# A change to a kernel

A Trainium2 kernel in raw Bass. Each change is traced through the code before it is run; then its result is given, and at the end why.

## The inputs

From the reference program:

~~~python
kernel_name = 'mk_gnn_resnorm_d4_gnn_r16_b71bc1'
~~~

The reference program's inputs, by name, type and shape:

~~~text
x: float32 [6250, 128]
src: int32 [106250]
dst: int32 [106250]
L0_gnn_lin_w: float32 [128, 128]
L0_gnn_lin_b: float32 [128]
L0_gnn_weight: float32 [3, 128, 128]
L0_gnn_w_ih: float32 [384, 128]
L0_gnn_w_hh: float32 [384, 128]
L0_gnn_b_ih: float32 [384]
L0_gnn_b_hh: float32 [384]
L1_gnn_hyperedge_weight: float32 [6250]
L1_gnn_W: float32 [128, 128]
L1_gnn_b: float32 [128]
L1_gnn_gamma: float32 [128]
L1_gnn_beta: float32 [128]
L2_gnn_kernel: float32 [128, 128]
L2_gnn_kernel1: float32 [128, 128]
L2_gnn_kernel2: float32 [128, 128]
L2_gnn_gamma: float32 [128]
L2_gnn_beta: float32 [128]
L3_gnn_We1: float32 [256, 128]
L3_gnn_be1: float32 [128]
L3_gnn_We2: float32 [128, 128]
L3_gnn_be2: float32 [128]
L3_gnn_Wn1: float32 [256, 128]
L3_gnn_bn1: float32 [128]
L3_gnn_Wn2: float32 [128, 128]
L3_gnn_bn2: float32 [128]
~~~

## The kernel

This version passes the check below. Parts that the changes do not touch are left out, as marked.

~~~python
import math
from contextlib import ExitStack
import concourse.bass as bass
from concourse import mybir
F32 = mybir.dt.float32
F32R = mybir.dt.float32r
F16 = mybir.dt.float16
BF16 = mybir.dt.bfloat16
I32 = mybir.dt.int32
I16 = mybir.dt.int16
U8 = mybir.dt.uint8
ALU = mybir.AluOpType
ACT = mybir.ActivationFunctionType
AX_X = mybir.AxisListType.X
P = 128
N = 6250
E = 106250
NB = (N + P - 1) // P
NBP = 52
NP = NBP * P
CB = 2
CN = CB * P
NODE_ITERS = NP // (2 * CN)
NC = 2 * NODE_ITERS
EC = 832
E_FULL = E // EC
CH = 8
T = -(-((E + NB * (P - 1)) // P) // (2 * CH)) * 2 * CH
PASS_ITERS = T // (2 * CH)
TP = T + 2 * CH
assert TP == -(-T // P) * P
W = 132
SC = 16
EDGE_TILES = P * EC // P
PAD_NODE = NB * P
NODE_BITS = 13
TG = -(-T // P)
MASKB = 128
ST = 250
# ... lines 40 to 46 stand in the diff
assert (E - 1) // RUN <= NP - EXT
GROUPS = 13
GW = NP // GROUPS
KT = 4
TURNS = NBP // KT
TW = KT * GW
ROW = NBP * GW
CELLS = GROUPS * P * ROW
assert CELLS % GW == 0 and CELLS & (1 << 17) - 1 == 0 and P * EC < 1 << 17
RING = 4
SL = 8
SLW = EC // SL
SLE = P * SLW
# ... lines 60 to 66 stand in the diff
EDGE_PASS = 6
FLIPPED = 4
LOW = 12
PARTS = 3
PW = P + 1
PROW = PARTS * PW + 1
DX = EXT_BLOCKS * P
class Count:
    def __init__(self, sem, base):
        self.sem, self.base = sem, base
def wait(eng, sem, value):
    if isinstance(value, int) and value <= 0:
        return
    if isinstance(sem, Count):
        eng.wait_ge(sem.sem, value + sem.base)
    else:
        eng.wait_ge(sem, value)
def turns(eng, count, body, peeled=1):
    for i in range(peeled):
        body(i)
    with eng.Fori(peeled, count) as i:
        body(i)
def gnn(nc, d):
    ctx = ExitStack()
    with ctx:
        def sb(name, shape, dt=F32):
            return ctx.enter_context(nc.sbuf_tensor(name, shape, dt))
        def sem(name):
            return ctx.enter_context(nc.semaphore(name))
        def dram(name, shape, dt=F32):
            return nc.dram_tensor(name, shape, dt, kind="Internal").ap()
        def sb_as(name, other, shape, dt=F32):
            with nc.sbuf_tensor(other, [shape[0], math.prod(shape[1:])], F32R) as t:
                pass
            return t, sb(name, shape, dt)
        lower_r, x_nm = sb_as("x_nm", "lower_r", [P, NBP, P])
        x_fm = sb("x_fm", [P, NP])
        acc = sb("acc", [P, NBP * W])
        stage_r, stage = sb_as("stage", "stage_r", [P, NBP * W])
        tiles_r, big = sb_as("big", "tiles_r", [P, 2 * NP])
        gather_idx = sb("gather_idx", [P, TP], I32)
        local = sb("local", [P, TP])
        block_of = sb("block_of", [P, T], I16)
        cell_at = sb("cell_at", [P, EC], I32)
        cell_val = sb("cell_val", [P, EC], F16)
        rows_r, rows = sb_as("rows", "rows_r", [P, 2 * CH, W])
        onehot = sb("onehot", [P, 2 * CH, P])
        idx_ring = sb("idx_ring", [P, 2 * SC], I32)
        val_ring = sb("val_ring", [P, 2 * SC], I32)
        w_late = sb("w_late", [P, 10 * P])
        w_hh = sb("w_hh", [P, 3 * P])
        w_lin = sb("w_lin", [P, P])
        w_hyper = sb("w_hyper", [P, P])
        ident = sb("ident", [P, P])
        ident_h = sb("ident_h", [P, P], BF16)
        ones = sb("ones", [P, P])
        iota = sb("iota", [P, P])
        lower = sb("lower", [P, P])
        sel_blocks = sb("sel_blocks", [P, P])
        step_down = sb("step_down", [P, P])
        tile_iota = sb("tile_iota", [P, TP], F16)
        cols = sb("cols", [P, 24])
        small = sb("small", [P, 6, NBP])
        hyper_w = sb("hyper_w", [P, NBP])
        mv = sb("mv", [P, NBP, 2])
        mv_chunk = sb("mv_chunk", [P, 2, CB, 2])
        bst = sb("bst", [P, NST, 6])
        bmv = sb("bmv", [P, 2])
        st6 = sb("st6", [P, 2, CB, 6])
        row0 = sb("row0", [1, P])
        ext_f = sb("ext_f", [P, 40 + 3 * SL])
        ext_i = sb("ext_i", [P, 24 + 2 * SL], I32)
        slab_f = sb("slab_f", [P, 6, SL])
        group_f = sb("group_f", [P, 2, GROUPS + 3])
        need = sb("need", [P, GROUPS + 3], I32)
        ext_val = sb("ext_val", [P, EXT_BLOCKS], F16)
        ps = ctx.enter_context(nc.psum_tensor("ps", [P, 8, 512], F32))
        acc_nm = acc[:, :].rearrange("p (b w) -> p b w", w=W)
        stage_nm = stage[:, :].rearrange("p (b w) -> p b w", w=W)
        stage_rows = stage[:, 0:NP].rearrange("p (b f) -> p b f", f=P)
        upper_rows = stage_r[:, 0:NP].rearrange("p (b f) -> p b f", f=P)
        lower_rows = lower_r[:, :].rearrange("p (b f) -> p b f", f=P)
        parts = big[:, 0:NBP * PROW // 2].bitcast(BF16).rearrange("p (b w) -> p b w", w=PROW)
        w_comb = w_late[:, 0:9 * P].rearrange("p (l m) -> p l m", l=3)
        w_att = w_late[:, 0:3 * P]
        w_e1 = w_late[:, 3 * P:5 * P]
        w_e2 = w_late[:, 5 * P:6 * P]
        w_n1 = w_late[:, 6 * P:8 * P]
        w_n2 = w_late[:, 8 * P:9 * P]
        be1_rows = w_late[:, 9 * P:10 * P]
        bn2_rows = w_late[:, 0:P]
        S8 = 858
        edge_a = [acc[:, k * S8:(k + 1) * S8] for k in range(8)]
        edge_b = [big[:, k * S8:(k + 1) * S8] for k in range(6)]
        dst_e, src_e, next_e, int_a, int_b, packed = [edge_a[k][:, 0:EC].bitcast(I32) for k in range(6)]
        bins = edge_a[6][:, 0:EC]
        slot_addr = edge_a[7][:, 0:EC].bitcast(I32)
        ee, ones_row, scan, prod, pos0 = [edge_b[k][:, 0:EC] for k in range(5)]
        mask = edge_b[5][:, 0:EC // 4].bitcast(U8)
        KEYS = SLW + HALO
        keyx = stage[:, NBP * W - SL * KEYS:NBP * W].rearrange("p (s c) -> p s c", s=SL)
# ... lines 168 to 174 stand in the diff
        h = tail + 4 * (EQ_W // 2)
        count_b, base = big[:, h:h + MASKB], big[:, h + MASKB:h + 2 * MASKB]
        tiny = big[:, h + 2 * MASKB:h + 2 * MASKB + 24]
        tiny_i = big[:, h + 2 * MASKB + 24:h + 2 * MASKB + 32].bitcast(I32)
        assert h + 2 * MASKB + 32 <= 2 * NP and EQ_W % 2 == 0
        diag = scan[:, 0:MASKB]
        def slabs(t):
            return t.rearrange("p (s c) -> p s c", s=SL)
        def slab(n):
            return slice(n * SLW, (n + 1) * SLW)
        edge_x = slabs(edge_a[0][:, 0:EC + SL].bitcast(I32))
        dst_s = edge_a[1][:, 0:EC].bitcast(I32)
        assert EC + SL <= S8
        src_s = edge_a[2][:, 0:EC].bitcast(I32)
        ahead = edge_a[3][:, 0:EC]
        place = edge_a[4][:, 0:EC]
        chunk = edge_a[5][:, 0:EC].bitcast(I32)
        col_v = edge_a[6][:, 0:EC].bitcast(I32)
        first = edge_a[7][:, 0:EC]
        extra_n, extra = edge_b[4][:, 0:EC], edge_b[5][:, 0:EC]
        tile_ge = big[:, NP + 6 * CN:NP + 6 * CN + TP]
        pair_rows, pair_a, pair_b = [acc[:, 4 * EC + k * TP:4 * EC + (k + 1) * TP].bitcast(I32)
                                     .rearrange("p (g e) -> p g e", g=TG) for k in range(3)]
        pair_f = big[:, NP + 6 * CN + TP:NP + 6 * CN + 2 * TP].rearrange("p (g e) -> p g e", g=TG)
        pair_src = big[:, tail + TP:tail + 2 * TP].rearrange("p (g e) -> p g e", g=TG)
        blk0_h = big[:, tail:tail + EC // 2].bitcast(F16)
        mask_h = [edge_b[2 + s][:, 0:EC // 2].bitcast(F16) for s in range(2)]
        assert 4 * EC + 3 * TP <= NBP * W and 6 * CN + 2 * TP <= 14 * CN and 2 * TP <= 4 * (EQ_W // 2)
        pair_idx = sb("pair_idx", [P, TG], I32)
        pair_blk = sb("pair_blk", [P, TG])
        flag = sb("flag", [P, 1], I32)
        real_block = sb("real_block", [P, 1])
        raw_w = stage[:, 0:10 * P].rearrange("p (m f) -> p m f", f=P)
        tr_w = stage[:, 10 * P:16 * P].rearrange("p (m f) -> p m f", f=P)
        carry_row = stage[0:1, 16 * P:16 * P + SL * P + 1]
        assert 16 * P + SL * P + 1 <= NBP * W - SL * KEYS
        last_run, carried, extras, extra_base, extra_ends = [slab_f[:, k, :] for k in range(5)]
        carry_in = onehot[0:1, 0:SL, :].rearrange("p t e -> p (t e)")
        back = onehot[:, SL:SL + 2 * len(BACK), :]
        rows_flat = rows[:, :, :].rearrange("p t w -> p (t w)")
        onehot_flat = onehot[:, :, :].rearrange("p t e -> p (t e)")
        zeros_h = rows_flat.bitcast(F16)[:, 0:TW]
        zeros_b = rows_flat.bitcast(BF16)[:, 0:GW]
        tile32 = [big[:, s * TW:(s + 1) * TW] for s in range(3)] + [rows_flat[:, 0:TW]]
        tile_r = [tiles_r[:, s * TW:(s + 1) * TW] for s in range(3)] + [rows_r[:, 0:TW]]
        raw_on = [onehot_flat.bitcast(F16)[:, s * TW:(s + 1) * TW] for s in range(2)]
        raw_big = raw_on + [big[:, tail + s * TW // 2:tail + (s + 1) * TW // 2].bitcast(F16) for s in range(2)]
        raw_att = raw_on + [x_fm[:, s * TW // 2:(s + 1) * TW // 2].bitcast(F16) for s in range(2)]
        assert 3 * TW <= NP and 2 * CH * W >= TW and tail + TW <= 2 * NP
        assert NBP * PROW // 2 <= tail
        ext_cut = big[:, NP:NP + DX]
        edges = dram("edges", (P * EC, 1), I32)
        edges_half = dram("edges_half", (P * EC, 1), I32)
        adj_t = dram("adj_t", (CELLS + P * EC, 1), F16)
# ... lines 229 to 240 left out
        def S(name):
            if name not in made:
                made[name] = sem(name)
            return made[name]
        row_landed = [Count(S(name), 16 * EC // 2) for name in ("at_written0", "at_written1")] + \
# ... lines 246 to 278 left out
        def tile_blocks(eng, c, which="block"):
# ... lines 280 to 472 left out
        def matrix_pe(p, pe):
            w, mode = WIDTHS[p], MODES[p]
            def body(n, g, first_turn, i):
                wait(pe, S("group_out"), groups_before(p) + n - 1 + LOOPED * i)
                for t in range(TURNS):
# ... lines 478 to 480 left out
                    for m in range(KT):
# ... lines 482 to 510 left out
                        tile, moving, width = (raw_tile(p, s), parts, PARTS * PW) if mode == "parts" else \
                            (tile32[s], stage_nm, w)
                        tile = tile[:, m * GW:(m + 1) * GW]
                        for j in range(1 if n == 0 and k >= NB else KT):
                            last = nc.tensor.matmul(psum_nm(p, n, j, width), tile[:, j * P:(j + 1) * P], moving[:, k, 0:width],
# ... lines 516 to 624 left out
        def edge_pe(pe):
            def body(i):
                for h in range(2):
# ... lines 628 to 649 left out
                    for g, tiles in groups(P):
                        wait(pe, S("added"), CH * (c - 2) + tiles[-1] + 1)
# ... lines 652 to 657 left out
        def edge_dve(dve):
# ... lines 659 to 667 left out
            def body(i):
                for h in range(2):
# ... lines 670 to 672 left out
                    for u in range(CH):
# ... lines 674 to 676 left out
                        wait(dve, S("added"), CH * c + u)
                        nc.vector.tensor_tensor(dst, psum_sum(h, u, P), dst, ALU.add).then_inc(S("added"), 1)
# ... lines 679 to 718 left out
        def stats_dve(dve, c, s, sem, added):
# ... lines 720 to 722 left out
            wait(dve, added, c + 1)
# ... lines 724 to 796 left out
            return t[:, bass.ds(i * 2 * CB, 2 * CB), 0:w]
        def split_act(p, act, source, w, ready):
            def first(i):
                ready(i)
                act.sem_inc(S("act_held"), 1)
                nc.scalar.copy(four(part(0), i, w), four(source, i, w)).then_inc(S("split_upper"), 1)
            def second(i):
                wait(act, Q("split_rest", p - 3), i + 1)
                act.sem_inc(S("act_held"), 1)
                nc.scalar.copy(four(part(1), i, w), four(stage_nm, i, w)).then_inc(S("split_middle"), 1)
            turns(act, NODE_ITERS, first)
            turns(act, NODE_ITERS, second)
        def split_dve(p, dve, source, w):
            def first(i):
                wait(dve, Q("split_upper", p - 3), i + 1)
                hold(dve)
                rest(four(stage_nm, i, w), four(source, i, w), four(part(0), i, w)).then_inc(S("split_rest"), 1)
            def second(i):
                wait(dve, Q("split_middle", p - 3), i + 1)
                hold(dve)
                rest(four(part(2), i, w), four(stage_nm, i, w), four(part(1), i, w))
            turns(dve, NODE_ITERS, first)
            turns(dve, NODE_ITERS, second)
        @block.sync
        def _(sp):
            sp.wait_ge(S("padded"), 3)
            for view, name, off in ((dst_e, "dst", 0), (src_e, "src", 0), (next_e, "dst", 1)):
                full = E_FULL * EC + off
                sp.dma_start(view[0:E_FULL, :], d[name][off:full].rearrange("(p c) -> p c", c=EC))\
                    .then_inc(S("edges_in"), 16)
                sp.dma_start(view[E_FULL:E_FULL + 1, 0:E - full], d[name][full:E].rearrange("(p c) -> p c", p=1))\
                    .then_inc(S("edges_in"), 16)
            sp.dma_start(raw_w[:, 0, :], d["L0_gnn_lin_w"]).then_inc(S("weights_in"), 16)
            sp.dma_start(raw_w[:, 1:4, :], d["L0_gnn_w_ih"].rearrange("(m p) f -> p m f", p=P)).then_inc(S("weights_in"), 16)
            sp.dma_start(raw_w[:, 4:7, :], d["L0_gnn_w_hh"].rearrange("(m p) f -> p m f", p=P)).then_inc(S("weights_in"), 16)
            sp.dma_start(raw_w[:, 7:10, :], d["L0_gnn_weight"].rearrange("m p f -> p m f")).then_inc(S("weights_in"), 16)
            sp.dma_start(w_hyper[:, :], d["L1_gnn_W"]).then_inc(S("weights_in"), 16)
            sp.wait_ge(S("packed_ready"), 1)
            sp.dma_start(edges.rearrange("(p c) a -> p (c a)", c=EC), packed).then_inc(S("edges_stored"), 16)
            for j, ap in ((LIN_B, d["L0_gnn_lin_b"]), (13, d["L0_gnn_b_ih"][0:P]), (14, d["L0_gnn_b_ih"][P:2 * P]),
                          (B_IN, d["L0_gnn_b_ih"][2 * P:3 * P]), (15, d["L0_gnn_b_hh"][0:P]),
                          (16, d["L0_gnn_b_hh"][P:2 * P]), (B_HN, d["L0_gnn_b_hh"][2 * P:3 * P]),
                          (HY_B, d["L1_gnn_b"]), (HY_G, d["L1_gnn_gamma"]), (HY_BE, d["L1_gnn_beta"]),
                          (AT_G, d["L2_gnn_gamma"]), (AT_BE, d["L2_gnn_beta"]), (N1_B, d["L3_gnn_bn1"])):
                sp.dma_start(col(j), vec(ap)).then_inc(S("vectors_in"), 16)
            sp.dma_start(col(E2_B), vec(d["L3_gnn_be2"])).then_inc(S("vectors_in"), 16)
            sp.wait_ge(S("edges_sorted"), 1)
            in_order = edges.rearrange("(s p c) a -> p s (c a)", s=SL, c=SLW)
            sp.dma_start(edge_x[:, :, 1:SLW + 1], in_order).then_inc(S("ordered_in"), 16)
            sp.dma_start(edge_x[1:P, :, 0:1], in_order[0:P - 1, :, SLW - 1:SLW], allow_slow_non_contiguous=True)\
                .then_inc(S("ordered_in"), 16)
            sp.dma_start(edge_x[0:1, 1:SL, 0:1], in_order[P - 1:P, 0:SL - 1, SLW - 1:SLW], allow_slow_non_contiguous=True)\
                .then_inc(S("ordered_in"), 16)
# ... lines 850 to 859 stand in the diff
            full = NB - 1
            sp.wait_ge(S("padded"), 5)
            sp.dma_start(hyper_w[:, 0:full], d["L1_gnn_hyperedge_weight"][0:full * P].rearrange("(b p) -> p b", p=P),
                         allow_slow_non_contiguous=True).then_inc(S("hyper_in"), 16)
            sp.dma_start(hyper_w[0:N - full * P, full:NB], vec(d["L1_gnn_hyperedge_weight"][full * P:N]))\
                .then_inc(S("hyper_in"), 16)
            sp.wait_ge(S("ext_stored"), 16 * SL)
            sp.dma_start(ext_i[:, 0:EXT_BLOCKS], ext_node[0:DX, :].rearrange("(k p) a -> p (k a)", p=P),
                         allow_slow_non_contiguous=True).then_inc(S("ext_in"), 16)
            sp.wait_ge(S("hyper_in"), 32)
            end_stage(sp, nc.sync)
            for p in range(GRU_LAYERS):
                matrix_sp(p, sp) if p else first_sp(sp)
                end_stage(sp, nc.sync)
                if p == GRU_LAYERS - 1:
                    sp.wait_ge(S("padded"), 6)
                    x_in(sp)
                end_stage(sp, nc.sync)
            for ap, src in ((w_att[:, 0:P], d["L2_gnn_kernel"]), (w_att[:, P:2 * P], d["L2_gnn_kernel1"]),
                            (w_att[:, 2 * P:3 * P], d["L2_gnn_kernel2"]),
                            (w_e1[:, 0:P], d["L3_gnn_We1"][0:P, :]), (w_e1[:, P:2 * P], d["L3_gnn_We1"][P:2 * P, :]),
                            (w_e2, d["L3_gnn_We2"]), (w_n1[:, 0:P], d["L3_gnn_Wn1"][0:P, :]),
                            (w_n1[:, P:2 * P], d["L3_gnn_Wn1"][P:2 * P, :]), (w_n2, d["L3_gnn_Wn2"]),
                            (be1_rows, d["L3_gnn_be1"].rearrange("(a n) -> a n", a=1).to_broadcast([P, P]))):
                sp.dma_start(ap, src).then_inc(S("sp_moved"), 16)
            sp.wait_ge(S("sp_moved"), 16 * 10)
            end_stage(sp, nc.sync)
            matrix_sp(3, sp)
            end_stage(sp, nc.sync)
            sp.wait_ge(S("degree_ready"), 1)
            sp.dma_start(degree_row.rearrange("(b p) a -> p (b a)", p=P), small[:, 4, :],
                         allow_slow_non_contiguous=True).then_inc(S("sp_moved"), 16)
            sp.wait_ge(S("sp_moved"), 16 * 11)
            end_stage(sp, nc.sync)
            matrix_sp(4, sp)
            end_stage(sp, nc.sync)
            end_stage(sp, nc.sync)
            end_stage(sp, nc.sync)
            end_stage(sp, nc.sync)
            end_stage(sp, nc.sync)
            end_stage(sp, nc.sync)
            matrix_sp(5, sp)
            end_stage(sp, nc.sync)
            sp.dma_start(bn2_rows, d["L3_gnn_bn2"].rearrange("(a n) -> a n", a=1).to_broadcast([P, P]))\
                .then_inc(S("sp_moved"), 16)
            sp.wait_ge(S("sp_moved"), 16 * 12)
            end_stage(sp, nc.sync)
            end_stage(sp, nc.sync)
            def edge_out(i):
                sp.wait_ge(S("p_staged"), 2 * i + 2)
                sp.dma_start(table[bass.ds(i * 2 * CN, 2 * CN), :].rearrange("(b p) f -> p b f", p=P),
                             stage_rows[:, bass.ds(i * 2 * CB, 2 * CB), :]).then_inc(S("sp_moved"), 16)
            turns(sp, NODE_ITERS, edge_out)
# ... lines 913 to 928 left out
        def _(pool):
            nc.gpsimd.memset(rows[:, :, :], 0.0).then_inc(S("consts"), 1)
            step = Steps(pool, "const_steps", 0)
            step(nc.gpsimd.iota(slabs(ee), pattern=[[SLE, SL], [1, SLW]], base=0, channel_multiplier=SLW,
# ... lines 933 to 935 left out
            for far in range(1, len(BACK) + 1):
                for n, base_at in ((far - 1, far), (len(BACK) + far - 1, far - P)):
                    step(nc.gpsimd.affine_select(out=back[:, n, :], in_=ident[:, :], compare_op=ALU.not_equal, fill=1.0,
# ... lines 939 to 941 left out
            step(nc.gpsimd.tensor_copy(ident_h[:, :], ident[:, :]))
# ... lines 943 to 966 left out
            with pool.If(pool.value_load(flag[0:1, 0:1], min_val=0, max_val=E)):
                for r, out in enumerate((edges_half, edges)):
                    pool.wait_ge(S("addr_ready"), r + 1)
                    def scatter(i, r=r, out=out):
                        turn = EC // SC * r + i
# ... lines 972 to 980 left out
                    with pool.Fori(0, EC // SC) as i:
                        scatter(i)
                    if r == 0:
                        nc.gpsimd.dma_start(packed, edges_half.rearrange("(p c) a -> p (c a)", c=EC))\
# ... lines 985 to 993 left out
            def zeroed(at):
                pool.wait_ge(S("zeroed"), pool.value_load(need[0:1, at:at + 1], min_val=1, max_val=len(ZEROED)))
                pool.sem_inc(rows_opened, 1)
            def slab_written(n):
                pool.wait_ge(S(f"at_written{n % 2}"), 16 * SLW * (n // 2 + 1))
                pool.sem_inc(S("slab_done"), 1)
            for n in range(SL):
# ... lines 1001 to 1016 left out
                for c in range(SLW):
                    if n and c == SC:
                        slab_written(n - 1)
                    scatter_cells(adj_t, cell_at, f"at_written{n % 2}", n * SLW + c)
# ... lines 1021 to 1025 left out
        def _(act):
# ... lines 1027 to 1036 left out
            act.wait_ge(S("halo_in"), 32 * len(BACK))
# ... lines 1038 to 1220 left out
                        p_rows(c - 1, 1 - s)
            turns(act, NODE_ITERS, edge_halves)
            p_rows(NC - 1, 1)
            end_stage(act, nc.scalar)
            edge_act(act)
            end_stage(act, nc.scalar)
            def node_mlp(i):
                for s in range(2):
                    c = 2 * i + s
                    act.wait_ge(S("hid_ready"), c + 1)
                    wait(act, S("mesh_ready"), c - 1)
                    nc.scalar.activation(tmp(1, s), ps[:, 2 + s, 0:CN], ACT.Relu, bias=col(N1_B)).then_inc(S("hid_copied"), 1)
            turns(act, NODE_ITERS, node_mlp)
            end_stage(act, nc.scalar)
            norm_act(3, act)
            end_stage(act, nc.scalar)
        @block.tensor
        def _(pe):
            pe.wait_ge(S("consts"), 2)
            pe.wait_ge(S("sums_asked"), 1)
            nc.tensor.matmul(ps[:, 7, 0:1], ones[:, :], tiny[:, 0:1], start=True, stop=True).then_inc(S("sums_given"), 1)
            pe.wait_ge(S("flag_ready"), 1)
            with pe.If(pe.value_load(flag[0:1, 0:1], min_val=0, max_val=E)):
                for r in range(2):
                    pe.wait_ge(S("sort_asked"), 3 * r + 1)
                    nc.tensor.matmul(ps[:, 6, 0:1], count_b, ones[:, 0:1], start=True, stop=True)\
                        .then_inc(S("sort_given"), 1)
                    pe.wait_ge(S("sort_asked"), 3 * r + 2)
                    nc.tensor.matmul(ps[:, 6, 1:2], lower[:, :], tiny[:, 1:2], start=True, stop=True)\
                        .then_inc(S("sort_given"), 1)
                    pe.wait_ge(S("sort_asked"), 3 * r + 3)
                    nc.tensor.matmul(ps[:, 5, 0:MASKB], lower[:, :], count_b, start=True, stop=False)
                    nc.tensor.matmul(ps[:, 5, 0:MASKB], ones[:, :], diag, start=False, stop=True)\
                        .then_inc(S("sort_given"), 1)
            pe.wait_ge(S("weights_in"), 80)
            for j in range(10):
                last = nc.tensor.transpose(ps[:, j // 4, (j % 4) * P:(j % 4 + 1) * P], raw_w[:, j, :], ident[:, :])
            last.then_inc(S("w_given"), 1)
            pe.wait_ge(S("sums_asked"), 2)
            for n in range(SL):
                last = nc.tensor.matmul(ps[0:1, 5 + n // 4, (n % 4) * P:(n % 4 + 1) * P], slabs(scan)[:, n, SLW - 1:SLW],
                                        ident[:, :], start=True, stop=True)
            last.then_inc(S("sums_given"), 1)
            pe.wait_ge(S("sums_asked"), 3)
            for n in range(SL):
                last = nc.tensor.matmul(ps[:, 7, n:n + 1], carry_row[:, n * P:(n + 1) * P], ones[0:1, 0:1],
                                        start=True, stop=True)
            last.then_inc(S("sums_given"), 1)
            pe.wait_ge(S("w_taken"), 1)
            for l in range(GRU_LAYERS):
                last = nc.tensor.matmul(ps[:, 1 + l, 0:3 * P], tr_w[:, 3 + l, :],
                                        tr_w[:, 0:3, :].rearrange("p m f -> p (m f)"), start=True, stop=True)
            last.then_inc(S("w_given"), 1)
# ... lines 1274 to 1295 stand in the diff
                    nc.tensor.matmul(ps[:, 3, 0:SL], lower[:, :], extras, start=True, stop=True)
                    nc.tensor.matmul(ps[:, 3, SL:2 * SL], ones[:, :], extras, start=True, stop=True)
                    nc.tensor.matmul(ps[:, 3, 2 * SL:2 * SL + 2], ones[:, :], group_f[:, 0, 0:2], start=True, stop=True)\
                        .then_inc(S("sums_given"), 1)
                if n == 1:
                    pe.wait_ge(S("sums_asked"), 5)
                    nc.tensor.matmul(ps[:, 3, 0:GROUPS - 1], ones[:, :], group_f[:, 0, 0:GROUPS - 1], start=True, stop=True)\
                        .then_inc(S("sums_given"), 1)
                pe.wait_ge(S("spill_ready"), n + 1)
                if n < SL - 1:
# ... lines 1306 to 1313 stand in the diff
                wait(pe, F("flip_taken", "_h0x"), c + 1)
                wait(pe, S("h0_ready"), c - 1)
                nc.tensor.matmul(ps[:, s, 0:CN], w_lin[:, :], tmp(1, s), start=True, stop=True)\
                    .then_inc(S("h0_product"), 1)
            def h0_rows(c, s):
                pe.wait_ge(S("h0_kept"), c + 1)
                wait(pe, S("h0_staged"), c - 1)
                for b in range(CB):
                    last = nc.tensor.transpose(ps[:, 6 + s, b * P:(b + 1) * P], tmp(2, s)[:, b * P:(b + 1) * P],
                                               ident[:, :])
                last.then_inc(S("h0_rows"), 1)
            def h0(i):
                for s in range(2):
                    c = 2 * i + s
                    flip_pe("_h0x", pe, tmp(0, s), c, s, F("cut", "_h0x"))
                    if not (isinstance(i, int) and c == 0):
                        h0_product(c - 1, 1 - s)
                    if not (isinstance(i, int) and i == 0):
                        h0_rows(c - 2, s)
            turns(pe, NODE_ITERS, h0, peeled=2)
            h0_product(NC - 1, 1)
            h0_rows(NC - 2, 0)
            h0_rows(NC - 1, 1)
            pe.wait_ge(S("h0_staged"), NC)
            pe.wait_ge(S("sums_asked"), 6)
            nc.tensor.matmul(ps[:, 2, 0:1], count_b, ones[:, 0:1], start=True, stop=True).then_inc(S("sums_given"), 1)
            pe.wait_ge(S("sums_asked"), 7)
            nc.tensor.matmul(ps[:, 2, 2:3], lower[:, :], tiny[:, 1:2], start=True, stop=True).then_inc(S("sums_given"), 1)
            pe.wait_ge(S("pair_cols"), 1)
            nc.tensor.matmul(ps[:, 2, 3:4], lower[:, :], tiny[:, 5:6], start=True, stop=True).then_inc(S("pair_sums"), 1)
            pe.wait_ge(S("pair_cols"), 2)
            nc.tensor.matmul(ps[:, 2, 4:5], step_down[:, :], tiny[:, 7:8], start=True, stop=True).then_inc(S("pair_sums"), 1)
            pe.wait_ge(S("pair_cols"), 3)
            for g in range(TG):
                last = nc.tensor.matmul(ps[:, 3, T // 2 + 2 * g:T // 2 + 2 * g + 2], tile_ge[:, g * P:(g + 1) * P],
                                        tiny[:, 8:10], start=True, stop=True)
            last.then_inc(S("pair_sums"), 1)
            pe.wait_ge(S("pairs_ready"), 2)
            for j in range(2):
                last = nc.tensor.matmul(ps[:, 2 + j, 0:T // 2], sel_blocks[:, :],
                                        tile_ge[:, j * (T // 2):(j + 1) * (T // 2)], start=True, stop=True)
            last.then_inc(S("pair_sums"), 1)
            pe.wait_ge(S("pair_values"), 1)
            for n, values in enumerate((pair_f, pair_src)):
                for g in range(TG):
                    last = nc.tensor.transpose(ps[:, (0, 6)[n] + g // 4, (g % 4) * P:(g % 4 + 1) * P],
                                               values[:, g, :], ident[:, :])
            last.then_inc(S("pair_flipped"), 1)
            end_stage(pe, nc.tensor)
            for p in range(GRU_LAYERS):
                matrix_pe(p, pe) if p else first_pe(pe)
                end_stage(pe, nc.tensor)
                def flip_new(c, s, p=p):
# ... lines 1367 to 1500 left out
        def _(dve):
# ... lines 1502 to 1508 left out
            nc.vector.memset(keyx[:, :, SLW:], -1.0)
# ... lines 1510 to 1554 left out
            step(nc.vector.tensor_scalar(slabs(dst_s), edge_x[:, :, 1:SLW + 1], (1 << NODE_BITS) - 1, None, ALU.bitwise_and))
            step(nc.vector.tensor_scalar(slabs(prod.bitcast(I32)), edge_x[:, :, 0:SLW], (1 << NODE_BITS) - 1, None,
                                         ALU.bitwise_and))
            step(nc.vector.tensor_scalar(slabs(src_s), edge_x[:, :, 1:SLW + 1], NODE_BITS, None, ALU.logical_shift_right))
            step(nc.vector.tensor_tensor(scan, dst_s, prod.bitcast(I32), ALU.not_equal))
            step(nc.vector.tensor_tensor(prod, scan, ee, ALU.mult))
            step(nc.vector.tensor_tensor_scan(scan, ones_row, prod, 0.0, ALU.mult, ALU.max))
            dve.sem_inc(S("sums_asked"), 1)
            dve.wait_ge(S("sums_given"), 2)
            nc.vector.tensor_copy(carry_in[:, 0:512], ps[0:1, 5, :])
            step(nc.vector.tensor_copy(carry_in[:, 512:1024], ps[0:1, 6, :]))
            step(nc.vector.tensor_tensor_scan(carry_row[:, 1:513], ones_row[0:1, 0:512], carry_in[:, 0:512], 0.0,
                                              ALU.mult, ALU.max))
            nc.vector.tensor_tensor_scan(carry_row[:, 513:1025], ones_row[0:1, 0:512], carry_in[:, 512:1024],
                                         carry_row[:, 512:513], ALU.mult, ALU.max).then_inc(S("sums_asked"), 1)
            dve.wait_ge(S("sums_given"), 3)
            step(nc.vector.tensor_copy(carried, ps[:, 7, 0:SL]))
            step(nc.vector.tensor_tensor(slabs(ahead), slabs(scan), carried.unsqueeze(2).to_broadcast([P, SL, SLW]), ALU.max))
            step(nc.vector.tensor_tensor(ahead, ahead, ee, ALU.subtract))
            step(nc.vector.tensor_scalar(chunk, ahead, -1.0 / RUN, 0.001, ALU.mult, ALU.add))
            step(nc.vector.scalar_tensor_tensor(place, chunk, -float(RUN), ahead, ALU.mult, ALU.subtract))
            step(nc.vector.tensor_scalar(prod, place, 0.0, float(RUN), ALU.is_lt, ALU.mult))
            step(nc.vector.tensor_tensor(place, place, prod, ALU.add))
            step(nc.vector.tensor_tensor(chunk, ee, place, ALU.subtract))
            step(nc.vector.tensor_scalar(chunk, chunk, 1023, NODE_BITS, ALU.bitwise_and, ALU.logical_shift_left))
            step(nc.vector.tensor_tensor(chunk, chunk, src_s, ALU.bitwise_or))
            nc.vector.tensor_copy(keyx[:, :, 0:SLW], slabs(chunk)).then_inc(S("key_ready"), 1)
            dve.wait_ge(S("key_ready"), 1)
            dve.wait_ge(S("halo_in"), 32 * len(BACK))
            def same_keys(n):
                for r in range(TRIES):
                    done = TRIES * n + r
                    wait(dve, S("same_used"), done - 3)
                    own = keyx[:, n, 0:SLW]
                    behind = keyx[:, n, SHIFTS * r + 1:SHIFTS * r + 1 + SLW]
                    nc.vector.tensor_tensor(eq[done % 4], own.unsqueeze(1).to_broadcast([P, SHIFTS, SLW]),
                                            bass.AP(behind.tensor, behind.offset, [behind.ap[0], [1, SHIFTS], [1, SLW]]),
                                            ALU.is_equal).then_inc(S("same_ready"), 1)
            ee_i, behind_lo = prod.bitcast(I32), chunk
            behind_hi = ahead
            t_a, t_b, t_c = edge_a[0][:, 0:EC], place, prod
            t_ai, t_bi, t_ci = [t.bitcast(I32) for t in (t_a, t_b, t_c)]
            def cells(out, at_col, at_row, of):
                step(nc.vector.tensor_scalar(t_ai[:, of], at_row[:, of], P - 1, None, ALU.bitwise_and))
                step(nc.vector.tensor_scalar(t_bi[:, of], at_row[:, of], 7, None, ALU.logical_shift_right))
                step(nc.vector.scalar_tensor_tensor(t_c[:, of], t_ai[:, of], float(NBP), t_bi[:, of], ALU.mult, ALU.add))
                step(nc.vector.tensor_scalar(t_ai[:, of], at_col[:, of], 9, None, ALU.logical_shift_right))
                step(nc.vector.scalar_tensor_tensor(t_b[:, of], t_ai[:, of], float(P * NBP), t_c[:, of], ALU.mult, ALU.add))
                step(nc.vector.tensor_tensor(t_b[:, of], t_b[:, of], behind_hi[:, of], ALU.subtract))
                step(nc.vector.tensor_tensor(t_b[:, of], t_b[:, of], first[:, of], ALU.mult))
                step(nc.vector.tensor_tensor(t_ai[:, of], t_b[:, of], behind_hi[:, of], ALU.add))
                step(nc.vector.tensor_scalar(t_ai[:, of], t_ai[:, of], 9, None, ALU.logical_shift_left))
                step(nc.vector.tensor_scalar(t_ci[:, of], at_col[:, of], GW - 1, None, ALU.bitwise_and))
                step(nc.vector.tensor_tensor(t_b[:, of], t_ci[:, of], behind_lo[:, of], ALU.subtract))
                step(nc.vector.tensor_tensor(t_b[:, of], t_b[:, of], first[:, of], ALU.mult))
                step(nc.vector.tensor_tensor(t_ci[:, of], t_b[:, of], behind_lo[:, of], ALU.add))
                step(nc.vector.tensor_tensor(out[:, of], t_ai[:, of], t_ci[:, of], ALU.bitwise_or))
            def counted(n, limit):
# ... lines 1613 to 1618 stand in the diff
                    step(nc.vector.scalar_tensor_tensor(extra, ahead, 0.0, prod, ALU.is_lt, ALU.mult))
                    step(nc.vector.memset(slabs(ones_row)[:, :, 0:1], 0.0))
                    step(nc.vector.tensor_tensor_scan(extra_n, ones_row, extra, 0.0, ALU.mult, ALU.add))
                    step(nc.vector.tensor_copy(extras, slabs(extra_n)[:, :, SLW - 1]))
                    for k, groups_zeroed in enumerate(ZEROED[:2]):
                        counted(k, GW * (max(g for g in groups_zeroed if g < GROUPS - 1) + 1))
                    dve.sem_inc(S("sums_asked"), 1)
                    dve.wait_ge(S("sums_given"), 4)
                    step(nc.vector.tensor_copy(extra_ends, ps[:, 3, SL:2 * SL]))
                    step(nc.vector.tensor_tensor_scan(extra_base, ones[:, 0:SL], extra_ends, 0.0, ALU.mult, ALU.add))
                    step(nc.vector.tensor_tensor(extra_base, extra_base, extra_ends, ALU.subtract))
                    step(nc.vector.tensor_tensor(extra_base, extra_base, ps[:, 3, 0:SL], ALU.add))
                    step(nc.vector.tensor_scalar(extra_ends, extra_base, float(EXT - 1), None, ALU.add))
                    for at in range(2):
                        step(nc.vector.tensor_scalar(group_f[:, 1, 2 * at:2 * at + 2], ps[:, 3, 2 * SL:2 * SL + 2],
                                                     float((at + 1) * SLE - 1), None, ALU.is_le))
                    step(nc.vector.tensor_tensor(group_f[:, 1, 4:6], group_f[:, 1, 0:4:2], group_f[:, 1, 1:4:2], ALU.add))
                    step(nc.vector.tensor_scalar(need[:, GROUPS:GROUPS + 2], group_f[:, 1, 4:6], 1.0, None, ALU.add))
                    step(nc.vector.tensor_tensor(slabs(prod), slabs(extra_n),
                                                 extra_ends.unsqueeze(2).to_broadcast([P, SL, SLW]), ALU.add))
                    step(nc.vector.tensor_tensor(prod, prod, dst_s, ALU.subtract))
                    step(nc.vector.scalar_tensor_tensor(prod, ahead, -float(RUN), prod, ALU.is_le, ALU.mult))
                    step(nc.vector.tensor_tensor(col_v, prod, dst_s, ALU.add))
                    step(nc.vector.tensor_scalar(scan, dst_s, float(N), None, ALU.is_lt))
                    step(nc.vector.tensor_copy(ee_i, ee))
                    step(nc.vector.tensor_scalar(behind_lo, ee_i, GW - 1, None, ALU.bitwise_and))
                    step(nc.vector.tensor_scalar(ee_i, ee_i, 9, None, ALU.logical_shift_right))
                    step(nc.vector.tensor_scalar(behind_hi, ee_i, float(CELLS // GW), None, ALU.add))
                if n == 1:
                    for g in range(GROUPS - 1):
                        counted(g, GW * (g + 1))
                    dve.sem_inc(S("sums_asked"), 1)
                    dve.wait_ge(S("sums_given"), 5)
                    edges_to, many = group_f[:, 0, 0:GROUPS - 1], group_f[:, 1, 0:GROUPS - 1]
                    step(nc.vector.tensor_copy(edges_to, ps[:, 3, 0:GROUPS - 1]))
                    step(nc.vector.memset(many, 1.0))
                    for k in range(1, SL):
                        step(nc.vector.scalar_tensor_tensor(many, edges_to, float(k * SLE), many, ALU.is_gt, ALU.add))
                    nc.vector.tensor_copy(need[:, 0:GROUPS - 1], many).then_inc(S("need_ready"), 1)
                dve.wait_ge(S("same_used"), TRIES * (n + 1))
                nc.vector.tensor_copy(spill, ps[:, 6 + n % 2, SLW:KEYS]).then_inc(S("spill_ready"), 1)
                after = ps[:, 4 + n % 2, 0:4 * SLW].rearrange("p (m c) -> p c m", c=SLW)
                step(nc.vector.tensor_reduce(first[:, slab(n)], after, AX_X, ALU.add))
                step(nc.vector.tensor_scalar(cell_val[:, slab(n)], first[:, slab(n)], 1.0, None, ALU.add))
                dve.wait_ge(S("spill_added"), n + 1)
                step(nc.vector.scalar_tensor_tensor(first[:, slab(n)], ps[:, 6 + n % 2, 0:SLW], 0.0, scan[:, slab(n)],
                                                    ALU.is_equal, ALU.mult))
                cells(cell_at, col_v, src_s, slab(n))
                dve.sem_inc(S("cells_ready"), 1)
            found, where, unused = ext_f[:, 40 + SL:40 + 2 * SL], ext_f[:, 40 + 2 * SL:40 + 3 * SL], ext_f[:, 40:40 + SL]
            step(nc.vector.scalar_tensor_tensor(extra, dst_s, 1.0, extra, ALU.add, ALU.mult))
            step(nc.vector.tensor_reduce(found, slabs(extra), AX_X, ALU.add))
            dve.wait_ge(S("consts"), 2)
# ... lines 1672 to 1756 left out
            for n, out in enumerate((local, gather_idx)):
# ... lines 1758 to 1953 left out
~~~

## The check

Each version is built for the chip and then run in the instruction-level simulator with its race detector on. The run must end, and the outputs must be finite and agree with the reference within bounds. A version can fail by a data race, a semaphore race, a deadlock, NaN or inf, wrong values, a read of memory that it has not written, or a refusal by the build. The simulator fills memory that was never written with NaN and refuses most reads of bytes that still belong to an earlier tile.

## Change 1, to the kernel above

~~~diff
--- before.py
+++ after.py
@@ -40,7 +40,7 @@
 NST = N // ST
 EPS = 1e-5
 GRU_LAYERS = 3
-RUN = 277
+RUN = 289
 HALO = RUN - 1
 EXT = NB * P
 EXT_BLOCKS = NBP - NB
@@ -60,7 +60,7 @@
 SHIFTS = 12
 TRIES = HALO // SHIFTS
 BACK = [min(SLW, HALO - d * SLW) for d in range(-(-HALO // SLW))]
-assert HALO % SHIFTS == 0 and RUN > SLW and SL * SLE == P * EC
+assert HALO % SHIFTS == 0 and TRIES % 4 == 0 and RUN > SLW and SL * SLE == P * EC
 ZEROED = [(GROUPS - 1, 0, 1), (2, 3, 4, 5), (6, 7, 8, 9, 10, 11)]
 PASS_TURNS = GROUPS * TURNS
 LOOPED = 4
@@ -168,7 +168,7 @@
         spill = big[:, 6 * S8:6 * S8 + HALO]
         assert 6 * S8 + HALO <= NP
         tail = NP + 14 * CN
-        EQ_W = EC + 2 * HALO
+        EQ_W = SHIFTS * SLW
         eq = [big[:, tail + k * EQ_W // 2:tail + (k + 1) * EQ_W // 2].bitcast(BF16)[:, 0:SHIFTS * SLW]
               .rearrange("p (m c) -> p m c", c=SLW) for k in range(4)]
         assert SHIFTS * SLW <= EQ_W
@@ -850,10 +850,11 @@
             sp.wait_ge(S("padded"), 4)
             x_in(sp)
             sp.wait_ge(S("key_ready"), 1)
-            for far, w in enumerate(BACK, 1):
-                ahead_by = slice(far * SLW, far * SLW + w)
-                sp.dma_start(keyx[0:P - far, :, ahead_by], keyx[far:P, :, 0:w]).then_inc(S("halo_in"), 16)
-                sp.dma_start(keyx[P - far:P, 0:SL - 1, ahead_by], keyx[0:far, 1:SL, 0:w]).then_inc(S("halo_in"), 16)
+            for at, end, name in ((0, 1, "halo_in"), (1, SL, "halo_rest")):
+                for far, w in enumerate(BACK, 1):
+                    ahead_by, last = slice(far * SLW, far * SLW + w), min(end, SL - 1)
+                    sp.dma_start(keyx[0:P - far, at:end, ahead_by], keyx[far:P, at:end, 0:w]).then_inc(S(name), 16)
+                    sp.dma_start(keyx[P - far:P, at:last, ahead_by], keyx[0:far, at + 1:last + 1, 0:w]).then_inc(S(name), 16)
             sp.wait_ge(S("consts"), 2)
             sp.dma_start(ext_node.rearrange("(p c) a -> p (c a)", p=P), zeros_h[:, 0:2 * (DX // P + SL)].bitcast(I32))\
                 .then_inc(S("ext_zero"), 16)
@@ -1274,22 +1275,24 @@
             def opened(bank, w):
                 nc.tensor.matmul(ps[:, bank, 0:w], ident_h[:, :], zeros_b[:, 0:w], start=True, stop=True,
                                  skip_group_check=True)
-            def added(bank, at, w, stationary, moving):
-                return nc.tensor.matmul(ps[:, bank, at:at + w], stationary, moving, start=False, stop=True,
+            def added(bank, of, stationary, moving):
+                return nc.tensor.matmul(ps[:, bank, of], stationary, moving, start=False, stop=True,
                                         skip_group_check=True)
             for n in range(SL):
-                for r in range(TRIES):
-                    pe.wait_ge(S("same_ready"), TRIES * n + r + 1)
-                    if r == 0:
-                        opened(4 + n % 2, 4 * SLW)
-                    if r == 0 and n == 0:
-                        opened(6, KEYS)
-                    u = (TRIES * n + r) % 4
-                    for m in range(0, SHIFTS, 4):
-                        added(4 + n % 2, 0, 4 * SLW, ident_h[:, :], eq[u][:, m:m + 4, :].rearrange("p m c -> p (m c)"))
-                    for m in range(SHIFTS):
-                        last = added(6 + n % 2, SHIFTS * r + m + 1, SLW, ident_h[:, :], eq[u][:, m, :])
-                    last.then_inc(S("same_used"), 1)
+                pe.wait_ge(S("same_ready"), TRIES * n + 1)
+                opened(4 + n % 2, 4 * SLW)
+                if n == 0:
+                    opened(6, KEYS)
+                def same_keys(i, n=n):
+                    for u in range(4):
+                        r = 4 * i + u
+                        pe.wait_ge(S("same_ready"), TRIES * n + r + 1)
+                        for m in range(0, SHIFTS, 4):
+                            added(4 + n % 2, slice(0, 4 * SLW), ident_h[:, :], eq[u][:, m:m + 4, :].rearrange("p m c -> p (m c)"))
+                        for m in range(SHIFTS):
+                            last = added(6 + n % 2, bass.ds(SHIFTS * r + m + 1, SLW), ident_h[:, :], eq[u][:, m, :])
+                        last.then_inc(S("same_used"), 1)
+                turns(pe, TRIES // 4, same_keys)
                 if n == 0:
                     pe.wait_ge(S("w_taken"), 2)
                     pe.wait_ge(S("sums_asked"), 4)
@@ -1306,8 +1309,8 @@
                     opened(6 + (n + 1) % 2, KEYS)
                 for k, w in enumerate(BACK):
                     if n < SL - 1:
-                        added(6 + (n + 1) % 2, 0, w, back[:, len(BACK) + k, :], spill[:, k * SLW:k * SLW + w])
-                    last = added(6 + n % 2, 0, w, back[:, k, :], spill[:, k * SLW:k * SLW + w])
+                        added(6 + (n + 1) % 2, slice(0, w), back[:, len(BACK) + k, :], spill[:, k * SLW:k * SLW + w])
+                    last = added(6 + n % 2, slice(0, w), back[:, k, :], spill[:, k * SLW:k * SLW + w])
                 last.then_inc(S("spill_added"), 1)
             pe.wait_ge(S("cells_ready"), SL)
             def h0_product(c, s):
@@ -1613,6 +1616,8 @@
                 step(nc.vector.tensor_scalar(prod, dst_s, float(limit), None, ALU.is_lt, ALU.add,
                                              accum_out=group_f[:, 0, n:n + 1]))
             for n in range(SL):
+                if n == 1:
+                    dve.wait_ge(S("halo_rest"), 32 * len(BACK))
                 same_keys(n)
                 if n == 0:
                     step(nc.vector.tensor_scalar(prod, place, 0.0, None, ALU.is_equal))
~~~

### Trace

1. Hunks in order.
 - `RUN` 277→289, so `HALO` 276→288.
 - New assert `TRIES % 4 == 0`; `TRIES` 23→24.
 - `EQ_W` 1384→1248, moving `eq`, `count_b`, `base`, `tiny` in `big`.
 - Halo DMAs are split into slab 0 (`halo_in`) and slabs 1..7 (`halo_rest`).
 - The PE same-key loop becomes `turns(pe, TRIES // 4, same_keys)`, with a register offset into PSUM banks 6 and 7; `added` takes a slice.
 - The two spill calls use `slice(0, w)`.
 - DVE waits for `halo_rest` before slab 1.

2. Constants. `SLW` = 832/8 = 104. `HALO % 12` = 0, `TRIES` = 24, `24 % 4` = 0, 289 > 104, and 8·128·104 = 128·832. `BACK` = [104, 104, 80], still three entries, so `back` keeps six matrices. `NP - EXT` = 6656 − 6272 = 384 and 106249//289 = 367, so that assert holds. `KEYS` = 392.

3. Does the wider `keyx` strike a neighbour? `NBP * W` = 6864 and 8·392 = 3136, so it starts at column 3728. `carry_row` ends at 2048+1024+1 = 3073. It stays clear, as the printed assert requires. `spill` ends at 5148+288 = 5436 ≤ 6656.

4. The tail of `big`: `tail` = 6656+3584 = 10240. Each `eq` holds 624 fp32 words, which are 1248 bf16 values, exactly `SHIFTS * SLW`. They end at 12736, which is `h`; `count_b` and the rest end at 12736+288 = 13024 ≤ 13312. `pair_src` ends at 10240+1792 = 12032, below 12736, and 1792 ≤ 2496 satisfies its assert. `raw_big` ends at 12288. No printed view newly overlaps `count_b` or `tiny`.

5. Do the keys remain right for 289? `place` is the distance from the run start modulo `RUN`, with a correction for a negative remainder. At remainder 288 the scaled value has fraction 0.9965+0.001, below 1, so truncation gives the lower chunk; a rounding conversion is corrected by `ALU.is_lt, ALU.mult` and the add. With at most 367 chunks the fp32 error is of order 1e-4 or less, under 0.001. Two edges at most 288 apart have chunk starts less than 1024 apart, so `1023` still tells them apart. A key is at most 2^23 − 1, exact in fp32. A chunk of 289 needs 288 shifts, which is `HALO`.

6. Halo DMAs, slab 0: `at=0, end=1`, `last = 1`. They write `keyx[0:P-far, 0:1]` and `keyx[P-far:P, 0:1]`, the latter from slab 1. Rest: `at=1, end=8`, `last = 7`, writing slabs 1..7 and, for the tail partitions, slabs 1..6 from 2..7. The union equals the old set; slab 7's tail partitions keep the −1 memset. For `far=3`, columns 312..392 fit. Every source is columns 0:w, which no halo DMA writes.

7. Semaphores: six DMAs of 16 on each name make 96, and both waits ask for `32 * len(BACK)` = 96, the full sum. The Trainium skill's DMA page warns that completions of several DMAs sharing a semaphore mix; waiting for the total of all six leaves no partial case.

8. Can DVE read an unlanded halo? `same_keys(0)` reads columns up to 276+1+11+104 = 392 of slab 0 only, covered by `halo_in`. Slabs 1 to 7 come after `dve.wait_ge(S("halo_rest"), ...)` at n==1. The code between reads no `keyx`. SP issues the rest DMAs before its `consts` wait, depending only on `key_ready`, so no cycle is formed.

9. ACT also waits `halo_in`, now a weaker event. What it does next is left out. The printed reader of the halo columns is DVE, so no fault can be derived from that line.

10. PE trips. For n=0 PE waits `same_ready ≥ 1`, opens banks 4 (416 columns) and 6 (392). `body(0)` waits 1,2,3,4. In `Fori(1, 6)` trip i=3 waits 13..16, and i=5 waits 21..24. For n=7, i=5 the last wait is 168+24 = 192. DVE produces 24 per slab, and buffer `done % 4` equals `u` because 24 is a multiple of 4. DVE's wait `done - 3` frees exactly the buffer used four tries earlier. `same_used` reaches `TRIES * (n + 1)`, which DVE awaits.

11. Is the dynamic output in range? Offset is 12·(4i+u)+m+1; the last is 12·23+12 = 288, plus 104 = 392 = `KEYS`, inside the opened columns and one 512-column bank. The bank index is static. Every output is fp32 and element-aligned. The opening matmul has `start=True` and the others `start=False`, so they add. The spill later reads `SLW:KEYS`, 288 columns, all opened.

12. Is bank reuse still ordered? Hoisting `opened(4 + n % 2)` keeps its `same_ready ≥ 24n+1` wait. DVE increments this only after finishing slab n−1, hence after its reads of bank 4+n%2 for slab n−2. `opened(6 + (n+1) % 2)` remains behind `spill_ready ≥ n+1`, likewise after DVE's slab n−1 read. The PSUM page says MATMULs complete in program order, so opening precedes the adds.

13. Is the register form legal? Register-valued waits and `bass.ds` slices already occur, for example `sp.wait_ge(S("p_staged"), 2 * i + 2)` and `four`. No printed matmul has a register-held output; the forty-eight offsets per body use builder registers, whose allocation is not printed. `n=n` binds the slab, and `last` is local to the body.

14. The spill: ranges 0:104, 104:208 and 208:288 match `spill` and `back[:, k, :]`; `slice(0, w)` gives the same targets as the old `0, w`.

15. Weighing: no ordering, size or count fails. The riskiest new access is the matmul to `bass.ds(SHIFTS * r + m + 1, SLW)`, kept in the opened bank by `opened(6, KEYS)` and its end at 392. A remaining risk is a builder limit on registers or the unseen ACT lines. The forecast is a pass.

Verdict before the run: it passes the check (chance of passing: 80 in 100).

### Result

The version passed the check. It also gave the right result on a Trainium2 chip.

## Why change 1 passed

A near version failed with a semaphore race:

~~~text
SemaphoreRace: Activation (I-8907) waits for semaphore $132 halo_in >= 96, which can be met by SP (I-88) (incremented it to 16), SP (I-89) (incremented it to 32), SP (I-90) (incremented it to 48), SP (I-91) (incremented it to 64), SP (I-92) (incremented it to 80), SP (I-93) (incremented it to 96) and also by SP (I-91) (incremented it to 64), SP (I-92) (incremented it to 80), SP (I-93) (incremented it to 96), SP (I-94) (incremented it to 112), SP (I-95) (incremented it to 128), SP (I-96) (incremented it to 144): on hardware the wait may pass after either.
~~~

From that version to this one:

~~~diff
--- before.py
+++ after.py
@@ -851,9 +851,9 @@
             x_in(sp)
             sp.wait_ge(S("key_ready"), 1)
-            for at, end in ((0, 1), (1, SL)):
+            for at, end, name in ((0, 1, "halo_in"), (1, SL, "halo_rest")):
                 for far, w in enumerate(BACK, 1):
                     ahead_by, last = slice(far * SLW, far * SLW + w), min(end, SL - 1)
-                    sp.dma_start(keyx[0:P - far, at:end, ahead_by], keyx[far:P, at:end, 0:w]).then_inc(S("halo_in"), 16)
-                    sp.dma_start(keyx[P - far:P, at:last, ahead_by], keyx[0:far, at + 1:last + 1, 0:w]).then_inc(S("halo_in"), 16)
+                    sp.dma_start(keyx[0:P - far, at:end, ahead_by], keyx[far:P, at:end, 0:w]).then_inc(S(name), 16)
+                    sp.dma_start(keyx[P - far:P, at:last, ahead_by], keyx[0:far, at + 1:last + 1, 0:w]).then_inc(S(name), 16)
             sp.wait_ge(S("consts"), 2)
             sp.dma_start(ext_node.rearrange("(p c) a -> p (c a)", p=P), zeros_h[:, 0:2 * (DX // P + SL)].bitcast(I32))\
@@ -1618,5 +1618,5 @@
             for n in range(SL):
                 if n == 1:
-                    dve.wait_ge(S("halo_in"), 64 * len(BACK))
+                    dve.wait_ge(S("halo_rest"), 32 * len(BACK))
                 same_keys(n)
                 if n == 0:
~~~

The place most easily broken is the split of the halo loads into slab 0 and slabs 1 to 7. Each half issues six DMAs of 16, so each half sums to 96. This version gives each half its own name: `for at, end, name in ((0, 1, "halo_in"), (1, SL, "halo_rest"))`. A wait for `32 * len(BACK)` = 96 on either name then asks for everything that name ever receives, and only its own six DMAs can meet it.

The near version put all twelve on `halo_in`, which climbs to 192, while waits for 96 remained; `act.wait_ge(S("halo_in"), 32 * len(BACK))` is the printed ACT one. The message lists two sets that can meet it: SP (I-88) to (I-93), or a set containing (I-94) to (I-96), increments from the second half. So 96 did not prove slab 0's halo had landed. The rule is in the message and in the Trainium skill's DMA page: DMAs in flight together on one semaphore complete in no fixed order, so an intermediate count does not say which data landed.

The second half needs its own wait, `dve.wait_ge(S("halo_rest"), 32 * len(BACK))`, placed before `same_keys(1)`, the first DVE read of slab 1's halo columns. The near version's `64 * len(BACK)` = 192 was itself a full total; the message blames the 96 wait.

The trace in hindsight. The forecast was right. Step 7 decided it: two names, six increments of 16 each, every printed wait at the full 96, the ACT wait of step 9 included. Step 6's union of slabs and step 8's wait placement support it.

Recounted, `TRIES` 24, `KEYS` 392, the `eq` end 12736, the tail end 13024 and the last `same_ready` value 192 all stand.

Step 9 rested on left-out ACT lines; it noted the weaker event. The near version's message concerns an ACT wait of this kind, and the pass settles that the unseen lines raise no fault in the check. Step 13's doubt about register-held matmul outputs and register allocation is settled by the build and by the right result on the chip. Step 5's rounding argument is consistent with the correct output.

To carry over. When a batch of DMAs is split so that a consumer can start after the first part, check that each part has its own semaphore and that every wait, on every engine, asks for that semaphore's full total, or else that each increment a wait does not count is ordered after that wait or after the increments it counts.
